# A change to a kernel

A Trainium2 kernel in raw Bass. Each change is traced through the code before it is run; then its result is given, and at the end why.

## The inputs

From the reference program:

~~~python
kernel_name = 'mk_flamingo_gated_d2_seqx_r4_0a4cf0'
~~~

The reference program's inputs, by name, type and shape:

~~~text
x: float32 [2, 1024, 256]
ctx_1024: float32 [2, 77, 256]
mask_BxS2_bf0: bool [2, 77]
g_xattn: float32 [2]
g_ffn: float32 [2]
L0_xattn_Wq: float32 [256, 256]
L0_xattn_bq: float32 [256]
L0_xattn_Wk: float32 [256, 256]
L0_xattn_bk: float32 [256]
L0_xattn_Wv: float32 [256, 256]
L0_xattn_bv: float32 [256]
L0_ffn_w_gate: float32 [768, 256]
L0_ffn_w_up: float32 [768, 256]
L0_ffn_w_down: float32 [256, 768]
L1_xattn_Wq: float32 [256, 256]
L1_xattn_bq: float32 [256]
L1_xattn_Wk: float32 [256, 256]
L1_xattn_bk: float32 [256]
L1_xattn_Wv: float32 [256, 256]
L1_xattn_bv: float32 [256]
L1_xattn_Wo: float32 [256, 256]
L1_xattn_bo: float32 [256]
L1_xattn_logit_scale: float32 [16]
L1_xattn_bias_table: float32 [257, 16]
L1_ffn_w_red: float32 [256, 16]
L1_ffn_wg: float32 [8, 16]
L1_ffn_W1: float32 [8, 256, 512]
L1_ffn_b1: float32 [8, 512]
L1_ffn_W2: float32 [8, 512, 256]
L1_ffn_b2: float32 [8, 256]
~~~

## The kernel

This version passes the check below. Parts that the changes do not touch are left out, as marked.

~~~python
import numpy as np
import concourse.bass as bass
from concourse import mybir
from contextlib import ExitStack
F32 = mybir.dt.float32
BF16 = mybir.dt.bfloat16
I16 = mybir.dt.int16
I32 = mybir.dt.int32
U8 = mybir.dt.uint8
ALU = mybir.AluOpType
ACT = mybir.ActivationFunctionType
AX = mybir.AxisListType
ds = bass.ds
P = 128
NB, S, D = 2, 1024, 256
NT = NB * S // P
TB = S // P
KEYS = 77
CH = D // P
H, HD = 16, 16
# ... lines 21 to 24 left out
VE = 2 * HD
F = 768
FJ = F // P
BLK = 32
QB = 512
NQB = NB * S // QB
HB = QB // 2
E, HID, G = 8, 512, 16
HJ = HID // P
NS = NT + E - 1
NP = NS // 2
# ... lines 36 to 43 stand in the diff
QMAX = 32767.0
# ... lines 45 to 50 stand in the diff
        self.ld_x = sem("ld_x")
        self.ld_x1 = sem("ld_x1")
# ... lines 53 to 56 left out
        self.ld_const = sem("ld_const")
        self.ld_w1 = sem("ld_w1")
# ... lines 59 to 65 stand in the diff
        self.ctxT_ps = sem("ctxT_ps")
        self.ctxT_sb = sem("ctxT_sb")
# ... lines 68 to 73 left out
        self.v0_ps = sem("v0_ps")
# ... lines 75 to 96 stand in the diff
        self.wstep_sb = sem("wstep_sb")
# ... lines 98 to 102 left out
        self.mv_a = sem("mv_a")
# ... lines 104 to 111 stand in the diff
        self.yT_ps = sem("yT_ps")
# ... lines 113 to 121 left out
        self.rstd_b = sem("rstd_b")
# ... lines 123 to 147 stand in the diff
        self.dn_ps = sem("dn_ps")
# ... lines 149 to 173 left out
        self.rstd_d = sem("rstd_d")
# ... lines 175 to 180 left out
        self.lx_sb = sem("lx_sb")
# ... lines 182 to 191 stand in the diff
        self.h_ps = sem("h_ps")
# ... lines 193 to 198 left out
        self.rows_out0 = sem("rows_out0")
        self.rows_out1 = sem("rows_out1")
# ... lines 201 to 204 left out
        self.pool_past = sem("pool_past")
class Chain:
    def __init__(self, eng, sem):
        self.eng, self.sem, self.base, self.n = eng, sem, 0, 0
# ... lines 209 to 212 left out
    def link(self, ins):
        self.eng.wait_ge(self.sem, self.mark(ins))
    def enter(self, i, per):
        self.done, self.per = self.base + self.n, per
        self.base, self.n = self.done + i * per, 0
    def leave(self, times):
        assert self.n == self.per, (self.n, self.per)
        self.base, self.n = self.done + times * self.per, 0
def flamingo_kernel(nc, a, out):
    ctx = ExitStack()
    with ctx:
        def sb(name, shape, dt=F32):
            return ctx.enter_context(nc.sbuf_tensor(name, shape, dt))
        def sem(name):
# ... lines 227 to 236 stand in the diff
        TMP = sb("tmp", [P, 6144])
# ... lines 238 to 240 left out
        def part(reg, off, shape, dt=F32):
            n = int(np.prod(shape[1:]))
            words = n if dt in (F32, I32) else n // 2
            v = reg[0:shape[0], off:off + words]
            if dt != F32:
                v = v.bitcast(dt)
            if len(shape) == 3:
                v = v.rearrange("p (a b) -> p a b", a=shape[1])
            if len(shape) == 4:
                v = v.rearrange("p (a b c) -> p a b c", a=shape[1], b=shape[2])
            return v
        ident = sb("ident", [P, P])
# ... lines 253 to 255 left out
        before = sb("before", [P, P], BF16)
        headof = sb("headof", [P, 8])
        expand = part(BIGU, 10880, [H, D])
# ... lines 259 to 269 stand in the diff
        CTX = part(BIGU, 8192, [KEYS, NB, D])
        WK0 = part(BIGU, 0, [P, CH, D])
# ... lines 272 to 302 left out
        amY = sb("amY", [P, NT])
        amG = sb("amG", [P, NQB * FJ])
        amU = sb("amU", [P, NQB * FJ])
        amZ = sb("amZ", [P, 2 * NQB])
        amP = sb("amP", [P, 2 * NQB])
        sc = sb("scalars", [P, 32])
# ... lines 309 to 314 left out
        WK1 = part(BIGU, 9280, [P, CH, D])
        WV1 = part(BIGU, 9792, [P, CH, D])
# ... lines 317 to 320 left out
        bv1 = part(BIGU, 10304, [1, D])
# ... lines 322 to 329 left out
        KBD = sb("k_blockdiag", [P, NB * CH * 8, KEYS])
        V1 = sb("v1", [KEYS, NB * H, VE])
# ... lines 332 to 350 left out
        WRT = part(BIGU, 11168, [G, D])
        wg = sb("wg", [E, G])
        wg2 = sb("wg2", [E, G])
        wgn = sb("wgn", [E, G])
        wss = sb("wss", [E, 3])
        WGNT = sb("wgnT", [G, E])
        GM = sb("gm", [P, CH, 32])
# ... lines 358 to 366 left out
        LM = sb("lm", [P, NT])
# ... lines 368 to 371 left out
        cnt_i = sb("cnt_i", [P, E], I32)
        tiles_e = sb("tiles_e", [P, E])
# ... lines 374 to 380 stand in the diff
        eslot = sb("eslot", [P, NS])
        EXPS = sb("exp_of_slot", [P, NS], I32)
        YW = YT[:, :, :].rearrange("p a b -> p (a b)")
        rb = [part(BIGG, 8192, [P, NP + 1, ROW]), part(BIGU, 8192, [P, NP, ROW])]
        ys = part(YW, 0, [P, 2, D])
        ysT = part(YW, 512, [P, 2, D])
        hb = part(YW, 1024, [P, 2, HID])
# ... lines 388 to 394 stand in the diff
            return t // TB * TB + (t - NEAR) % TB
# ... lines 396 to 400 left out
        def _(sp):
# ... lines 402 to 405 left out
            def row(v):
# ... lines 407 to 424 left out
            sp.dma_start(WK1, chunks(a["L1_xattn_Wk"])).then_inc(s.ld_l1, 16)
            sp.dma_start(WV1, chunks(a["L1_xattn_Wv"])).then_inc(s.ld_l1, 16)
# ... lines 427 to 430 left out
            sp.dma_start(bv1, row(a["L1_xattn_bv"])).then_inc(s.ld_l1, 16)
            sp.dma_start(bo1[:, :], row(a["L1_xattn_bo"]).to_broadcast([P, D])).then_inc(s.ld_l1, 16)
            sp.dma_start(ls[:, :], a["L1_xattn_logit_scale"].rearrange("(h a) -> h a", a=1)).then_inc(s.ld_l1, 16)
            mask = a["mask_BxS2_bf0"].rearrange("b k -> (b k)").rearrange("(a n) -> a n", a=1)
            sp.dma_start(keep8[:, :], mask.to_broadcast([P, NB * KEYS])).then_inc(s.ld_l1, 16)
            sp.dma_start(mrow8[:, :], mask).then_inc(s.ld_l1, 16)
            sp.dma_start(WR, chunks(a["L1_ffn_w_red"])).then_inc(s.ld_l1, 16)
# ... lines 438 to 446 stand in the diff
            sp.dma_start(CM[0:1, :, :], mask16).then_inc(s.ld_const, 16)
# ... lines 448 to 462 left out
                         a["L1_ffn_W2"].rearrange("e (c p) h -> p e c h", p=P)).then_inc(s.ld_w2, 16)
# ... lines 464 to 475 stand in the diff
            c.link(pool.memset(ident[:, :], 0.0))
            c.link(pool.memset(ones[:, :], 1.0))
            c.link(pool.affine_select(out=ident[:, :], in_=ident[:, :], compare_op=ALU.not_equal, fill=1.0,
                                      base=0, pattern=[[-1, P]], channel_multiplier=1))
            pool.tensor_copy(onesb[:, :], ones[:, :])
            c.link(pool.memset(flipb[:, :], 0.0))
            c.link(pool.affine_select(out=flipb[:, :], in_=flipb[:, :], compare_op=ALU.not_equal, fill=1.0,
                                      base=-(P - 1), pattern=[[1, P]], channel_multiplier=1))
# ... lines 484 to 487 left out
            c.link(pool.affine_select(out=headof[:, :], in_=ones[:, 0:8], compare_op=ALU.is_ge, fill=0.0,
                                      base=0, pattern=[[-HD, 8]], channel_multiplier=1))
            c.link(pool.affine_select(out=headof[:, :], in_=headof[:, :], compare_op=ALU.is_ge, fill=0.0,
                                      base=HD - 1, pattern=[[HD, 8]], channel_multiplier=-1))
            c.link(pool.memset(expand, 1.0))
            c.link(pool.affine_select(out=expand, in_=expand, compare_op=ALU.is_ge, fill=0.0,
                                      base=0, pattern=[[1, D]], channel_multiplier=-HD))
            c.link(pool.affine_select(out=expand, in_=expand, compare_op=ALU.is_ge, fill=0.0,
                                      base=HD - 1, pattern=[[-1, D]], channel_multiplier=HD))
            c.link(pool.affine_select(out=before[:, :], in_=onesb[:, :], compare_op=ALU.is_gt, fill=0.0,
                                      base=0, pattern=[[1, P]], channel_multiplier=-1))
# ... lines 499 to 512 stand in the diff
                c.link(pool.tensor_scalar(ve[:, :], mv[:, :, 1], EPS, None, ALU.add))
                pool.tensor_tensor(rstd[:, :], ve[:, :], mhalf[:, 0:4], ALU.pow).then_inc(done, 1)
            def rstds_of(a, b, ready, done, n):
                pool.wait_ge(ready, n)
                c.link(pool.tensor_scalar(ve4[:, a:b], mv4[:, a:b, 1], EPS, None, ALU.add))
                pool.tensor_tensor(rstd4[:, a:b], ve4[:, a:b], mhalf[:, a:b], ALU.pow).then_inc(done, 1)
            def quantised(n, part_):
                b = slice(48 * n, 48 * (n + 1))
                if part_ == 0:
# ... lines 522 to 524 left out
                    pool.tensor_tensor(WNI, WN[:, b, :], wrec[:, b].unsqueeze(2).to_broadcast([P, 48, BLK]),
                                       ALU.mult).then_inc(s.wsteps_sb, 1)
                else:
                    pool.wait_ge(s.wround_sb, n + 1)
                    (pool.tensor_tensor(WN[:, b, :], WNI, wscale[:, b].unsqueeze(2).to_broadcast([P, 48, BLK]),
                                              ALU.mult)).then_inc(s.wq_sb, 1)
            for b in range(NB):
                rstds_of(b * TB, (b + 1) * TB, s.mv_a, s.rstd_a, (b + 1) * TB)
            for g in range(NT // 4):
# ... lines 534 to 536 left out
                if g < 3:
# ... lines 538 to 548 stand in the diff
                pool.tensor_copy(mask16[:, b, :].rearrange("p (h k) -> p h k", h=H),
                                 mrow3[:, b, :].unsqueeze(1).to_broadcast([1, H, KEYS]))
# ... lines 551 to 559 left out
            c.link(pool.tensor_copy(ext[:, 0:MAXD - 1], tabT[:, 0:1].to_broadcast([H, MAXD - 1])))
# ... lines 561 to 567 stand in the diff
                for ci in range(CH):
                    n = (b * CH + ci) * 8
                    last = pool.tensor_tensor(KBD[:, n:n + 8, :],
# ... lines 571 to 579 stand in the diff
            c.leave(NT // 4)
            pool.wait_ge(s.wo_sb, 1)
            pool.wait_ge(s.y_c, NT)
            pool.tensor_tensor(X[:, :, 0:D], X[:, :, 0:D], bo1[:, :].unsqueeze(1).to_broadcast([P, NT, D]),
                               ALU.add).then_inc(s.bo_added, 1)
            for n in range(NEAR):
                pool.wait_ge(s.ld_near, 16 * (n + 1))
                for k in range(3):
                    ins = pool.tensor_copy(BN[:, 3 * n + k, :], bstage)
                    if k < 2:
                        c.link(ins)
                        c.link(pool.tensor_tensor(bstage, bstage, BN[:, 3 * n + k, :], ALU.subtract))
                ins.then_inc(s.near_sb, 1)
# ... lines 593 to 614 stand in the diff
        def _(act):
            c = Chain(act, s.act_step)
            def copy(out_, in_, ready, n, done, **k):
                act.wait_ge(ready, n)
                act.activation(out_, in_, ACT.Copy, **k).then_inc(done, 1)
            act.wait_ge(s.consts, 1)
            act.wait_ge(s.ld_l0, 16 * 9)
            act.activation(tg[:, :], gates[:, :], ACT.Tanh).then_inc(s.tg_sb, 1)
# ... lines 623 to 658 left out
            for g in range(3):
                copy(FW[:, (3 + g) * 512:(4 + g) * 512], pb[g], s.wT_ps, g + 1, s.wT_sb)
# ... lines 661 to 667 stand in the diff
                    copy(GT[:, j, ds(q * QB, QB)], pb[j], s.gu_ps, FJ * q + j + 1, s.gu_sb)
# ... lines 669 to 678 stand in the diff
            act.wait_ge(s.scal_g, 1)
            with act.Fori(0, NQB) as q:
                c.enter(q, 2)
                for h in range(2):
# ... lines 683 to 686 left out
                    act.activation(sig[:, h, :], ng[:, h, :], ACT.Sigmoid, scale=sc[:, 12:13]).then_inc(s.sig_done, 1)
# ... lines 688 to 754 left out
            for g in range(NT // 4 + 1):
# ... lines 756 to 760 left out
                if g:
                    if g > 2:
                        act.wait_ge(s.lg_ps, g - 2)
# ... lines 764 to 771 stand in the diff
                copy(ysT[:, u, :], pb[u][:, 0:D], s.ysT_ps, 2 * i + u + 1, s.ysT_sb)
            def gelu(u, i):
# ... lines 774 to 785 stand in the diff
                gelu(0, i)
                for u in nxt:
                    transposed(u, i + 1)
                if len(now) > 1:
# ... lines 790 to 796 stand in the diff
            step(NP, (0,), (), ())
        @block.vector
        def _(dve):
            c = Chain(dve, s.dve_step)
            def stats(tiles, ready, after=None):
                if after is not None:
                    dve.wait_ge(*after)
                    dve.sem_inc(s.dve_past, 1)
                marks = [c.mark(dve.bn_stats(stat[:, u, :], x)) for u, x in enumerate(tiles)]
                dve.wait_ge(s.dve_step, marks[3])
                dve.sem_inc(s.dve_past, 1)
                for u in range(4):
                    dve.bn_aggr(mv[:, u, :], stat[:, u, :]).then_inc(ready, 1)
# ... lines 810 to 828 left out
            def y_in(g):
                for t in range(4 * g, 4 * g + 4):
                    if g:
                        dve.wait_ge(s.yT_ps, t - 3)
                    dve.tensor_scalar(ya[:, t % 4, :], X[:, t, 0:D], mv4[:, t, 0:1], rstd4[:, t:t + 1],
                                      ALU.subtract, ALU.mult).then_inc(s.y_a, 1)
            def y2_in(g):
                dve.wait_ge(s.rstd_b, g + 1)
                for u in range(4):
                    if g:
                        dve.wait_ge(s.y2T_ps, 4 * g + u - 3)
                    normalise(u, y2a[:, u, :], X[:, 4 * g + u, 0:D]).then_inc(s.y_b, 1)
# ... lines 841 to 847 left out
            for ci in range(CH):
# ... lines 849 to 856 stand in the diff
            dve.wait_ge(s.ld_ffn, 16 * 3)
            for g in range(NT // 4):
# ... lines 859 to 871 left out
                for u in range(4):
                    x = X[:, 4 * g + u, 0:D]
                    dve.wait_ge(s.o0_ps, 4 * g + u + 1)
                    dve.scalar_tensor_tensor(x, pb[4 + u][:, 0:D], rden[:, u:u + 1], x,
                                             ALU.mult, ALU.add).then_inc(s.x1_done, 1)
# ... lines 877 to 880 left out
            def step_of(k, amax, unit):
# ... lines 882 to 884 left out
                else:
                    scalar(k, amax, ALU.mult, unit)
                    scalar(k, sc[:, k:k + 1], ALU.mult, 1.0 / QMAX, ALU.max, TINY)
# ... lines 888 to 895 stand in the diff
                dve.tensor_scalar(YT[:, :, q * QB:(q + 1) * QB], YT[:, :, q * QB:(q + 1) * QB], sc[:, 11:12], MAGIC,
                                  ALU.mult, ALU.add).then_inc(s.tq_y, 1)
            dve.wait_ge(s.els_sb, 1)
            dve.tensor_scalar(hscale[:, :], els[:, :], 4.0, HD ** -0.5, ALU.min, ALU.mult).then_inc(s.hsc_sb, 1)
            c.link(dve.tensor_tensor(wg2[:, :], wg[:, :], wg[:, :], ALU.mult))
            dve.tensor_reduce(wss[:, 0:1], wg2[:, :], AX.X, ALU.add).then_inc(s.wss_sb, 1)
# ... lines 902 to 904 left out
            dve.tensor_scalar(bo1[:, :], bo1[:, :], tg[:, 1:2], None, ALU.mult).then_inc(s.wo_sb, 1)
            with dve.Fori(0, NQB) as q:
                c.enter(q, FJ)
                for j in range(FJ):
                    dve.wait_ge(s.gu_sb, FJ + FJ * q + j + 1)
                    c.mark(dve.tensor_reduce(amG[:, ds(FJ * q + j, 1)], GT[:, j, ds(q * QB, QB)], AX.X, ALU.max,
# ... lines 911 to 920 stand in the diff
                                         bk1[:, ci:ci + 1], cscale[:, ci:ci + 1], ALU.add, ALU.mult))
            dve.tensor_tensor(K1T[:, :, :], K1T[:, :, :], keep.unsqueeze(1).to_broadcast([P, CH, NB * KEYS]),
                              ALU.mult).then_inc(s.k1_sb, 1)
            dve.wait_ge(s.wnorm_sb, 1)
# ... lines 925 to 931 stand in the diff
            def half(h):
# ... lines 933 to 937 left out
            def gated(q, h, mark):
                dve.wait_ge(s.dve_step, mark)
                dve.scalar_tensor_tensor(GT[:, half(h), ds(q * QB, QB)], sig[:, h, :].rearrange("p (j n) -> p j n", j=3),
                                         MAGIC / U16, ng[:, h, :].rearrange("p (j n) -> p j n", j=3),
                                         ALU.subtract, ALU.mult).then_inc(s.z_done, 1)
# ... lines 943 to 951 left out
            with dve.Fori(0, NQB) as q:
# ... lines 953 to 959 left out
                largest_up(q, 1)
# ... lines 961 to 973 stand in the diff
            with dve.Fori(0, NQB) as q:
                c.enter(q, 2)
                for h in range(2):
                    dve.wait_ge(s.nzu_done, 2 * q + h + 1)
                    dve.tensor_tensor(GT[:, half(h), ds(q * QB, QB)], nz[:, h, :].rearrange("p (j n) -> p j n", j=3),
                                      nu[:, h, :].rearrange("p (j n) -> p j n", j=3), ALU.mult).then_inc(s.p_done, 1)
                for h in range(2):
                    dve.wait_ge(s.p_done, 2 + 2 * q + h + 1)
                    c.mark(dve.tensor_reduce(amP[:, ds(2 * q + h, 1)], GT[:, half(h), ds(q * QB, QB)], AX.XY, ALU.max,
# ... lines 983 to 990 stand in the diff
                dve.tensor_scalar(b, b, sc[:, 20:21], MAGIC, ALU.mult, ALU.add).then_inc(s.tq_p, 1)
            scalar(21, sc[:, 19:20], ALU.mult, tg[:, 2:3])
            with dve.Fori(0, NT // 4) as i:
                c.enter(i, 4)
                t = 4 * i
                for u in range(4):
                    dve.wait_ge(s.dn_ps, t + u + 1)
                    dve.scalar_tensor_tensor(rows(t + u), pb[u][:, 0:D], sc[:, 21:22], rows(t + u),
                                             ALU.mult, ALU.add).then_inc(s.x2_done, 1)
# ... lines 1000 to 1054 left out
            def router_in(a, b):
                for p in range(a, b):
                    t = tile_at(p)
                    dve.wait_ge(s.rstd_d, 1 if p < TB else 2 if p < NT - NEAR else 3)
                    if p >= 4:
# ... lines 1060 to 1072 stand in the diff
            dve.tensor_copy(LGB[:, :, NEAR:TB, :], lg[:, :, 0:TB - NEAR, 0:E])
            c.link(dve.tensor_copy(LGB[:, :, 0:NEAR, :], lg[:, :, TB - NEAR:TB, 0:E]))
            c.link(dve.tensor_reduce(LM[:, :], LG, AX.X, ALU.max))
            LMB = LM[:, :].unsqueeze(2).to_broadcast([P, NT, E])
            dve.tensor_tensor(LX, LG, LMB, ALU.subtract).then_inc(s.lx_sb, 1)
# ... lines 1078 to 1081 left out
            dve.tensor_copy(OHB[:, :, :], OH).then_inc(s.oh_sb, 1)
# ... lines 1083 to 1089 stand in the diff
            c.link(dve.tensor_scalar(cnt_i[:, :], cnt_i[:, :], 7, None, ALU.arith_shift_right))
# ... lines 1091 to 1095 left out
            c.link(dve.tensor_tensor(CUM, pb[0][:, 0:NT * E].rearrange("p (t e) -> p t e", e=E),
# ... lines 1097 to 1108 stand in the diff
                e = dve.value_load(EXPS[0:1, ds(2 * i + u, 1)], min_val=0, max_val=E - 1)
                dve.wait_ge(s.h_ps, 2 * i + u + 1)
                dve.tensor_tensor(hb[:, u, :], pb[2 + u], B1[:, ds(e * HID, HID)], ALU.add).then_inc(s.hb_sb, 1)
# ... lines 1112 to 1114 left out
            def result(u, i, first=False):
                row = rb[u][:, ds(i, 1), :].rearrange("p a c -> p (a c)")
# ... lines 1117 to 1126 stand in the diff
                    bias1(u, i)
                for u in prev:
                    result(u, i - 1, first)
# ... lines 1130 to 1137 stand in the diff
            c.leave(1)
# ... lines 1139 to 1147 left out
        def _(pe):
            def mm(out_, lhsT, rhs, first, last):
                return pe.matmul(out_, lhsT=lhsT, rhs=rhs, start=first, stop=last)
# ... lines 1151 to 1162 left out
            def keysT(ps, w, done):
                for dj in range(CH):
                    for ci in range(CH):
                        ins = mm(ps[:, dj * NB * KEYS:(dj + 1) * NB * KEYS], w[:, ci, dj * P:(dj + 1) * P],
                                 CTXT[:, ci, :], ci == 0, ci == CH - 1)
                ins.then_inc(done, 1)
            def values(ps, w, bias, done):
                for b in range(NB):
                    for ci in range(CH):
                        mm(ps[0:KEYS, b * D:(b + 1) * D], CTXT[:, ci, b * KEYS:(b + 1) * KEYS], w[:, ci, :], ci == 0, False)
                    ins = mm(ps[0:KEYS, b * D:(b + 1) * D], ones[0:1, 0:KEYS], bias, False, True)
                ins.then_inc(done, 1)
# ... lines 1175 to 1237 left out
            def layer1_operands():
# ... lines 1239 to 1245 left out
                pe.wait_ge(s.pool_consts, 1)
# ... lines 1247 to 1265 stand in the diff
            for n, w in enumerate((WGT, WUT)):
# ... lines 1267 to 1417 left out
            for t in range(NT - 1):
                n = NT - 1 - t
# ... lines 1420 to 1426 stand in the diff
            W1f = W1.rearrange("p n h -> p (n h)")
# ... lines 1428 to 1487 left out
~~~

## The check

Each version is built for the chip and then run in the instruction-level simulator with its race detector on. The run must end, and the outputs must be finite and agree with the reference within bounds. A version can fail by a data race, a semaphore race, a deadlock, NaN or inf, wrong values, a read of memory that it has not written, or a refusal by the build. The simulator fills memory that was never written with NaN and refuses most reads of bytes that still belong to an earlier tile.

## Change 1, to the kernel above

~~~diff
--- before.py
+++ after.py
@@ -36,8 +36,9 @@
 MAXD = 128
 NEAR = 2
 EXT = NEAR * P + KEYS - 1
-ROW = D + 4
-NMR, RSTD, COEF, IDC = D, D + 1, D + 2, D + 3
+ROW = D + 2
+NMR, RSTD = D, D + 1
+KINDS = 5
 EPS = 1e-5
 MAGIC = 1.5 * 2.0 ** 23
 U16 = 2.0 ** 16
@@ -45,6 +46,10 @@
 TINY = 1e-12
 NEG = -(2.0 ** 126)
 NOWHERE = 1 << 20
+GATHERS = (1, 1, 2, 4, 4, 4, 4, 3)
+AHEAD = 12
+MX, MG, MZ, MU, MP = 1, 2, 3, 4, 5
+CSC, K1, V1S, WRT_, WGT_, GMS = 1, 2, 3, 4, 5, 6
 class Signals:
     def __init__(self, sem):
         self.ld_l0 = sem("ld_l0")
@@ -59,7 +64,6 @@
         self.ld_w2 = sem("ld_w2")
         self.ld_b1 = sem("ld_b1")
         self.ld_b2 = sem("ld_b2")
-        self.pads_written = sem("pads_written")
         self.ext_stored = sem("ext_stored")
         self.consts = sem("consts")
         self.pool_consts = sem("pool_consts")
@@ -75,22 +79,17 @@
         self.v0_sb = sem("v0_sb")
         self.els_sb = sem("els_sb")
         self.hsc_sb = sem("hsc_sb")
-        self.csc_ps = sem("csc_ps")
-        self.k1_ps = sem("k1_ps")
+        self.l1_ps = sem("l1_ps")
         self.csc_sb = sem("csc_sb")
         self.k1_sb = sem("k1_sb")
-        self.v1_ps = sem("v1_ps")
         self.v1_sb = sem("v1_sb")
         self.kbd_sb = sem("kbd_sb")
         self.ext_sb = sem("ext_sb")
-        self.wrT_ps = sem("wrT_ps")
         self.wrT_sb = sem("wrT_sb")
         self.wss_sb = sem("wss_sb")
         self.wnorm_sb = sem("wnorm_sb")
         self.wgn_sb = sem("wgn_sb")
-        self.wgT_ps = sem("wgT_ps")
         self.wgT_sb = sem("wgT_sb")
-        self.gm_ps = sem("gm_ps")
         self.gm_sb = sem("gm_sb")
         self.tg_sb = sem("tg_sb")
         self.wo_sb = sem("wo_sb")
@@ -104,8 +103,6 @@
         self.rstd_a = sem("rstd_a")
         self.keep_sb = sem("keep_sb")
         self.slots_sb = sem("slots_sb")
-        self.am_u = sem("am_u")
-        self.ar_u = sem("ar_u")
         self.wn_sb = sem("wn_sb")
         self.scal_u = sem("scal_u")
         self.y_a = sem("y_a")
@@ -123,25 +120,19 @@
         self.y_b = sem("y_b")
         self.y2T_ps = sem("y2T_ps")
         self.y2T_sb = sem("y2T_sb")
-        self.ax_sb = sem("ax_sb")
-        self.ar_x = sem("ar_x")
+        self.am_sb = sem("am_sb")
+        self.ar_sb = sem("ar_sb")
         self.scal_x = sem("scal_x")
         self.tq_y = sem("tq_y")
         self.nq = sem("nq")
         self.gu_ps = sem("gu_ps")
         self.gu_sb = sem("gu_sb")
-        self.am_g = sem("am_g")
-        self.ar_g = sem("ar_g")
         self.scal_g = sem("scal_g")
         self.sig_done = sem("sig_done")
         self.z_done = sem("z_done")
-        self.am_z = sem("am_z")
-        self.ar_z = sem("ar_z")
         self.scal_z = sem("scal_z")
         self.nzu_done = sem("nzu_done")
         self.p_done = sem("p_done")
-        self.am_p = sem("am_p")
-        self.ar_p = sem("ar_p")
         self.scal_p = sem("scal_p")
         self.tq_p = sem("tq_p")
         self.no_done = sem("no_done")
@@ -182,10 +173,17 @@
         self.ex_sb = sem("ex_sb")
         self.oh_sb = sem("oh_sb")
         self.cnt_ps = sem("cnt_ps")
-        self.pos_sb = sem("pos_sb")
-        self.scattered = sem("scattered")
-        self.rows_in = sem("rows_in")
-        self.more_rows_in = sem("more_rows_in")
+        self.ln_row = sem("ln_row")
+        self.row_stored0 = sem("row_stored0")
+        self.row_stored1 = sem("row_stored1")
+        self.row_stored2 = sem("row_stored2")
+        self.coef_sb = sem("coef_sb")
+        self.vals_sb = sem("vals_sb")
+        self.place_sb = sem("place_sb")
+        self.at_row_sb = sem("at_row_sb")
+        self.owner_ps = sem("owner_ps")
+        self.owner_sb = sem("owner_sb")
+        self.gathered = [sem(f"gathered{n}") for n in range(len(GATHERS))]
         self.ys_sb = sem("ys_sb")
         self.ysT_ps = sem("ysT_ps")
         self.ysT_sb = sem("ysT_sb")
@@ -227,10 +225,9 @@
             return ctx.enter_context(nc.semaphore(name))
         bank = [ctx.enter_context(nc.psum_tensor(f"bank{i}", [P, 512], F32)) for i in range(8)]
         pb = [b[:, :] for b in bank]
-        rows_d = nc.dram_tensor("sorted_rows", [NS * P, ROW], F32).ap()
+        rows_d = nc.dram_tensor("token_rows", [NT * P, ROW], F32).ap()
         ext_d = nc.dram_tensor("bias_by_distance", [H, EXT], F32).ap()
         X = sb("x_rows", [P, NT, ROW])
-        XI = X[:, :, :].bitcast(I32)
         YT = sb("yT", [P, CH, NB * S])
         BIGG = sb("big_g", [P, FJ * NB * S])
         BIGU = sb("big_u", [P, FJ * NB * S])
@@ -259,11 +256,17 @@
         mhalf = sb("mhalf", [P, NT])
         half = sb("half", [E, 1])
         warm = sb("warm", [1, 1])
-        ids = sb("ids", [P, NT], I32)
+        lane_i = part(BIGG, 4608, [P, P], I32)
+        lane = sb("lane", [P, P], BF16)
+        turn_i = part(BIGG, 4864, [P, NT], I32)
+        self_i = part(BIGG, 4896, [P, NT], I32)
+        vals = sb("vals", [P, NT, KINDS], BF16)
+        rest = sb("rest", [P, NT])
         earlier = sb("earlier", [P, E, E])
-        slot_i = part(BIGG, 4608, [P, NS, E - 1], I32)
+        slot_i = part(BIGG, 4928, [P, NS, E - 1], I32)
         slot = sb("slot", [P, NS, E - 1])
-        rank_i = part(BIGG, 4800, [P, E], I32)
+        nth = sb("nth", [P, NS])
+        rank_i = part(BIGG, 5120, [P, E], I32)
         rank = sb("rank", [P, E])
         gates = sb("gates", [P, 4])
         tg = sb("tg", [P, 4])
@@ -374,7 +377,20 @@
         start_e = sb("start_e", [P, E])
         start128 = sb("start128", [P, E])
         pos_i = sb("pos_i", [P, NT], I32)
-        rid = sb("row_ids", [P, 2], I32)
+        rem_i = sb("rem_i", [P, NT], I32)
+        rem = sb("rem", [P, NT], BF16)
+        quo = sb("quo", [P, NT])
+        coef = sb("coef", [P, NT])
+        IN_SLOT = part(BIGU, 8832, [P, NT, NS])
+        PLACE = part(BIGU, 9216, [P, NT, KINDS * NS], BF16)
+        AT_ROW = part(BIGU, 10240, [P, NT, P], BF16)
+        KW = KBD[:, :, :].rearrange("p n k -> p (n k)")
+        owner = part(KW, 0, [P, KINDS, NS])
+        tok = part(KW, 128, [P, NS])
+        gone = part(KW, 160, [P, NS])
+        gid = part(KW, 192, [P, NS], I32)
+        sid = part(KW, 224, [P, NS], I32)
+        coef_s = part(KW, 256, [P, NS])
         mv4 = sb("mv4", [P, NT, 2])
         ve4 = sb("ve4", [P, NT])
         rstd4 = sb("rstd4", [P, NT])
@@ -388,7 +404,6 @@
         hT = part(YW, 2048, [P, 2, HID])
         res = part(YW, 3072, [P, 2, D])
         ob = part(YW, 3584, [P, 2, D])
-        pad = part(BIGG, 4864, [P, ROW])
         NPB = TB // 2
         FAR = NPB - NEAR // 2
         def position(t):
@@ -438,9 +453,6 @@
             sp.dma_start(wg[:, :], a["L1_ffn_wg"]).then_inc(s.ld_l1, 16)
             sp.dma_start(tab0[:, :], a["L1_xattn_bias_table"][0:1, :]).then_inc(s.ld_l1, 16)
             sp.dma_start(tabT, a["L1_xattn_bias_table"].rearrange("r h -> h r"), allow_slow_non_contiguous=True).then_inc(s.ld_ext, 16)
-            sp.wait_ge(s.pool_consts, 1)
-            sp.dma_start(rows_d.rearrange("(t p) c -> p t c", p=P),
-                         pad.unsqueeze(1).to_broadcast([P, NS, ROW])).then_inc(s.pads_written, 16)
             sp.wait_ge(s.ext_sb, 1)
             sp.dma_start(ext_d, ext).then_inc(s.ext_stored, 16)
             sp.wait_ge(s.const_sb, 1)
@@ -464,12 +476,12 @@
             sp.dma_start(B1, row(a["L1_ffn_b1"].rearrange("e h -> (e h)")).to_broadcast([P, E * HID])).then_inc(s.ld_b1, 16)
             sp.wait_ge(s.x3_done, NT)
             sp.dma_start(B2, row(a["L1_ffn_b2"].rearrange("e h -> (e h)")).to_broadcast([P, E * D])).then_inc(s.ld_b2, 16)
-            sp.wait_ge(s.scattered, 16 * NT)
             rows_t = rows_d.rearrange("(t p) c -> p t c", p=P)
-            for u in range(2):
-                sp.dma_start(rb[u][:, 0, :], rows_t[:, u, :]).then_inc(s.rows_in, 16)
-            for u in range(2):
-                sp.dma_start(rb[u][:, 1:, :], rows_t[:, 2 + u::2, :]).then_inc(s.more_rows_in, 16)
+            sp.wait_ge(s.ln_row, 1)
+            sp.dma_start(rows_t[:, 0:TB, :], X[:, 0:TB, :]).then_inc(s.row_stored0, 16)
+            sp.dma_start(rows_t[:, TB + NEAR:NT, :], X[:, TB + NEAR:NT, :]).then_inc(s.row_stored1, 16)
+            sp.wait_ge(s.ln_row, 2)
+            sp.dma_start(rows_t[:, TB:TB + NEAR, :], X[:, TB:TB + NEAR, :]).then_inc(s.row_stored2, 16)
         @block.gpsimd
         def _(pool):
             c = Chain(pool, s.pool_step)
@@ -499,14 +511,17 @@
             c.link(pool.affine_select(out=earlier[:, :, :], in_=ones[:, 0:E * E].rearrange("p (a b) -> p a b", a=E),
                                       compare_op=ALU.is_gt, fill=0.0, base=0, pattern=[[1, E], [-1, E]],
                                       channel_multiplier=0))
-            c.link(pool.iota(ids[:, :], pattern=[[P, NT]], base=0, channel_multiplier=1))
+            c.link(pool.iota(lane_i, pattern=[[1, P]], base=0, channel_multiplier=0))
+            c.link(pool.iota(turn_i, pattern=[[1, NT]], base=1, channel_multiplier=0))
+            c.link(pool.iota(self_i, pattern=[[0, NT]], base=0, channel_multiplier=1))
             c.link(pool.iota(slot_i, pattern=[[1, NS], [0, E - 1]], base=0, channel_multiplier=0))
             c.link(pool.iota(rank_i, pattern=[[-1, E]], base=E, channel_multiplier=0))
             pool.tensor_copy(slot[:, :, :], slot_i)
-            pool.tensor_copy(rank[:, :], rank_i)
-            c.link(pool.memset(pad, 0.0))
-            pool.iota(pad[:, IDC:IDC + 1].bitcast(I32), pattern=[[0, 1]], base=NOWHERE,
-                      channel_multiplier=0).then_inc(s.pool_consts, 1)
+            pool.tensor_copy(nth[:, :], slot_i[:, :, 0])
+            pool.tensor_copy(lane[:, :], lane_i)
+            pool.tensor_copy(vals[:, :, 0], turn_i)
+            pool.tensor_copy(vals[:, :, 1], self_i)
+            pool.tensor_copy(rank[:, :], rank_i).then_inc(s.pool_consts, 1)
             def rstds(t, mv_ready, done, per):
                 pool.wait_ge(mv_ready, t + 4)
                 pool.sem_inc(s.pool_past, 1)
@@ -538,11 +553,12 @@
                     quantised(g, 0)
             pool.wait_ge(s.ld_l1, 16 * 14)
             pool.tensor_scalar(keep, keep8[:, :], -1.0, 1.0, ALU.mult, ALU.add).then_inc(s.keep_sb, 1)
-            def all_max(k, ready, done):
-                pool.wait_ge(ready, 1)
+            def all_max(n):
+                pool.wait_ge(s.am_sb, n)
+                k = 2 * (n - 1)
                 pool.partition_all_reduce(sc[:, k + 1:k + 2], sc[:, k:k + 1], P,
-                                          bass.bass_isa.ReduceOp.max).then_inc(done, 1)
-            all_max(0, s.ax_sb, s.ar_x)
+                                          bass.bass_isa.ReduceOp.max).then_inc(s.ar_sb, 1)
+            all_max(MX)
             c.link(pool.tensor_scalar(mrow, mrow8[:, :], NEG, None, ALU.mult))
             mrow3 = mrow.rearrange("p (b k) -> p b k", b=NB)
             for b in range(NB):
@@ -561,7 +577,7 @@
             pool.tensor_copy(ext[:, MAXD - 1:EXT], tabT[:, 0:EXT - MAXD + 1]).then_inc(s.ext_sb, 1)
             pool.wait_ge(s.wss_sb, 1)
             pool.tensor_tensor(wss[:, 1:2], wss[:, 0:1], half[:, :], ALU.pow).then_inc(s.wnorm_sb, 1)
-            all_max(2, s.am_g, s.ar_g)
+            all_max(MG)
             pool.wait_ge(s.k1_sb, 1)
             K1B = K1T[:, :, :].rearrange("p c (b k) -> p c b k", b=NB)
             for b in range(NB):
@@ -571,9 +587,9 @@
                                               K1B[:, ci, b, :].unsqueeze(1).to_broadcast([P, 8, KEYS]),
                                               headof[:, :].unsqueeze(2).to_broadcast([P, 8, KEYS]), ALU.mult)
             last.then_inc(s.kbd_sb, 1)
-            all_max(4, s.am_z, s.ar_z)
-            all_max(6, s.am_u, s.ar_u)
-            all_max(8, s.am_p, s.ar_p)
+            all_max(MZ)
+            all_max(MU)
+            all_max(MP)
             with pool.Fori(0, NT // 4) as i:
                 c.enter(i, 1)
                 rstds(4 * i, s.mv_c, s.rstd_c, 1)
@@ -593,22 +609,32 @@
             rstds_of(0, TB, s.mv_d, s.rstd_d, TB)
             rstds_of(TB + NEAR, NT, s.mv_d, s.rstd_d, NT - NEAR)
             rstds_of(TB, TB + NEAR, s.mv_d, s.rstd_d, NT)
-            pool.wait_ge(s.pads_written, 16)
-            pool.wait_ge(s.pos_sb, 1)
-            for t in range(NT):
-                pool.indirect_dma_start(rows_d, bass.IndirectOffsetOnAxis(pos_i[:, t:t + 1], 0),
-                                        X[:, t, :], None).then_inc(s.scattered, 16)
-            def rows_out(u, t):
+            pool.wait_ge(s.coef_sb, 1)
+            c.link(pool.tensor_copy(vals[:, :, 2], coef[:, :]))
+            c.link(pool.tensor_tensor(rest[:, :], coef[:, :], vals[:, :, 2], ALU.subtract))
+            c.link(pool.tensor_copy(vals[:, :, 3], rest[:, :]))
+            c.link(pool.tensor_tensor(rest[:, :], rest[:, :], vals[:, :, 3], ALU.subtract))
+            pool.tensor_copy(vals[:, :, 4], rest[:, :]).then_inc(s.vals_sb, 1)
+            chunk = [n for n, k in enumerate(GATHERS) for _ in range(k)]
+            def gather(t):
+                pool.indirect_dma_start(rb[t % 2][:, t // 2, :], None, rows_d,
+                                        bass.IndirectOffsetOnAxis(gid[:, t:t + 1], 0)).then_inc(s.gathered[chunk[t]], 16)
+            def rows_out(t):
                 pool.wait_ge(s.res_sb, 2 + t + 1)
-                pool.sem_inc(s.pool_past, 1)
                 pool.indirect_dma_start(out.rearrange("b s d -> (b s) d"),
-                                        bass.IndirectOffsetOnAxis(rid[:, u:u + 1], 0),
-                                        res[:, u, :], None, bounds_check=NB * S - 1,
-                                        oob_is_err=False).then_inc(s.rows_out0 if u == 0 else s.rows_out1, 16)
-            with pool.Fori(0, NS // 2) as i:
-                rows_out(0, 2 * i)
-                rows_out(1, 2 * i + 1)
-            rows_out(0, NS - 1)
+                                        bass.IndirectOffsetOnAxis(sid[:, t:t + 1], 0),
+                                        res[:, t % 2, :], None, bounds_check=NB * S - 1,
+                                        oob_is_err=False).then_inc(s.rows_out0 if t % 2 == 0 else s.rows_out1, 16)
+            pool.wait_ge(s.row_stored0, 16)
+            pool.wait_ge(s.row_stored1, 16)
+            pool.wait_ge(s.row_stored2, 16)
+            pool.wait_ge(s.owner_sb, 1)
+            for t in range(AHEAD):
+                gather(t)
+            for t in range(NS):
+                rows_out(t)
+                if t + AHEAD < NS:
+                    gather(t + AHEAD)
             pool.wait_ge(s.rows_out0, 16 * (NS // 2 + 1))
             pool.wait_ge(s.rows_out1, 16 * (NS // 2))
         @block.scalar
@@ -661,7 +687,7 @@
             for q in range(NQB):
                 copy(YT[:, :, q * QB:(q + 1) * QB], YT[:, :, q * QB:(q + 1) * QB], s.tq_y, q + 1, s.nq, bias=-MAGIC)
             act.sem_inc(s.gu_sb, FJ)
-            act.wait_ge(s.pads_written, 16)
+            act.wait_ge(s.pool_consts, 1)
             act.wait_ge(s.wq_sb, 3)
             with act.Fori(0, NQB) as q:
                 for j in range(FJ):
@@ -669,10 +695,10 @@
             for g in range(6):
                 w = g if g < 3 else g + 3
                 copy(FW[:, w * 512:(w + 1) * 512], pb[(2, 3, 4)[g % 3]], s.wT_ps, 3 + g + 1, s.wT_sb)
-            copy(V1[:, :, 0:HD], pb[7][0:KEYS, :].rearrange("p (n d) -> p n d", d=HD), s.v1_ps, 1, s.v1_sb)
-            copy(WRT, pb[0][0:G, 0:D], s.wrT_ps, 1, s.wrT_sb)
-            copy(WGNT[:, :], pb[0][0:G, D:D + E], s.wgT_ps, 1, s.wgT_sb)
-            copy(GM[:, :, 0:E], pb[1][:, 0:CH * E].rearrange("p (c e) -> p c e", c=CH), s.gm_ps, 1, s.gm_sb)
+            copy(V1[:, :, 0:HD], pb[7][0:KEYS, :].rearrange("p (n d) -> p n d", d=HD), s.l1_ps, V1S, s.v1_sb)
+            copy(WRT, pb[0][0:G, 0:D], s.l1_ps, WRT_, s.wrT_sb)
+            copy(WGNT[:, :], pb[0][0:G, D:D + E], s.l1_ps, WGT_, s.wgT_sb)
+            copy(GM[:, :, 0:E], pb[1][:, 0:CH * E].rearrange("p (c e) -> p c e", c=CH), s.l1_ps, GMS, s.gm_sb)
             act.activation(warm[:, :], warm[:, :], ACT.Sigmoid)
             act.wait_ge(s.ld_const, 16 * 7)
             act.wait_ge(s.ext_stored, 16)
@@ -764,8 +790,12 @@
                     copy(lT[:, (g - 1) % 2, :], pb[4 + (g - 1) % 2][:, 0:P], s.lT_ps, g, s.lT_sb)
             act.wait_ge(s.lx_sb, 1)
             act.activation(LX, LX, ACT.Exp).then_inc(s.ex_sb, 1)
+            firsts = [sum(GATHERS[:n]) for n in range(len(GATHERS))]
             def normalised(u, i):
-                row = rb[u][:, ds(i, 1), :].rearrange("p a c -> p (a c)")
+                if 2 * i + u in firsts:
+                    n = firsts.index(2 * i + u)
+                    act.wait_ge(s.gathered[n], 16 * GATHERS[n])
+                row = rb[u][:, i, :]
                 act.activation(ys[:, u, :], row[:, 0:D], ACT.Identity, scale=row[:, RSTD:RSTD + 1],
                                bias=row[:, NMR:NMR + 1]).then_inc(s.ys_sb, 1)
             def transposed(u, i):
@@ -774,12 +804,10 @@
                 act.wait_ge(s.hb_sb, 2 * i + u + 1)
                 act.activation(hb[:, u, :], hb[:, u, :], ACT.Gelu).then_inc(s.gelu_sb, 1)
             act.activation(warm[:, :], warm[:, :], ACT.Gelu)
-            act.wait_ge(s.rows_in, 16 * 2)
             for u in range(2):
                 normalised(u, 0)
             for u in range(2):
                 transposed(u, 0)
-            act.wait_ge(s.more_rows_in, 16 * 2)
             for u in range(2):
                 normalised(u, 1)
             def step(i, now, nxt, nxt2):
@@ -790,7 +818,7 @@
                     gelu(1, i)
                 for u in nxt2:
                     normalised(u, i + 2)
-            with act.Fori(0, NP - 2) as i:
+            for i in range(NP - 2):
                 step(i, (0, 1), (0, 1), (0, 1))
             step(NP - 2, (0, 1), (0, 1), (0,))
             step(NP - 1, (0, 1), (0,), ())
@@ -849,8 +877,6 @@
                 ins = dve.tensor_scalar(K0T[:, ci, :], pb[2][:, ci * NB * KEYS:(ci + 1) * NB * KEYS],
                                         bk0[:, ci:ci + 1], D ** -0.5, ALU.add, ALU.mult)
             ins.then_inc(s.k0_sb, 1)
-            dve.wait_ge(s.pool_consts, 1)
-            dve.tensor_copy(XI[:, :, IDC], ids[:, :])
             dve.wait_ge(s.rstd_a, 1)
             y_in(0)
             moments0(1)
@@ -888,8 +914,8 @@
                     c.link(dve.reciprocal(sc[:, k + 1:k + 2], sc[:, k:k + 1]))
                     scalar(k + 1, sc[:, k + 1:k + 2], ALU.mult, unit)
             dve.wait_ge(s.dve_step, c.base + c.n)
-            dve.tensor_reduce(sc[:, 0:1], amY[:, :], AX.X, ALU.max).then_inc(s.ax_sb, 1)
-            dve.wait_ge(s.ar_x, 1)
+            dve.tensor_reduce(sc[:, 0:1], amY[:, :], AX.X, ALU.max).then_inc(s.am_sb, 1)
+            dve.wait_ge(s.ar_sb, MX)
             step_of(10, sc[:, 1:2], None)
             dve.wait_ge(s.y2T_sb, NT)
             for q in range(NQB):
@@ -911,10 +937,10 @@
                                              apply_absolute_value=True))
             c.leave(NQB)
             dve.wait_ge(s.dve_step, c.base)
-            dve.tensor_reduce(sc[:, 2:3], amG[:, :], AX.X, ALU.max).then_inc(s.am_g, 1)
-            dve.wait_ge(s.csc_ps, 1)
+            dve.tensor_reduce(sc[:, 2:3], amG[:, :], AX.X, ALU.max).then_inc(s.am_sb, 1)
+            dve.wait_ge(s.l1_ps, CSC)
             c.link(dve.tensor_copy(cscale[:, :], pb[5][:, 0:CH]))
-            dve.wait_ge(s.k1_ps, 1)
+            dve.wait_ge(s.l1_ps, K1)
             dve.wait_ge(s.keep_sb, 1)
             for ci in range(CH):
                 c.link(dve.tensor_scalar(K1T[:, ci, :], pb[6][:, ci * NB * KEYS:(ci + 1) * NB * KEYS],
@@ -925,7 +951,7 @@
             c.link(dve.tensor_scalar(wss[:, 1:2], wss[:, 1:2], 1e-4, None, ALU.max))
             c.link(dve.reciprocal(wss[:, 2:3], wss[:, 1:2]))
             dve.tensor_scalar(wgn[:, :], wg[:, :], wss[:, 2:3], None, ALU.mult).then_inc(s.wgn_sb, 1)
-            dve.wait_ge(s.ar_g, 1)
+            dve.wait_ge(s.ar_sb, MG)
             step_of(12, sc[:, 3:4], sc[:, 10:11])
             dve.sem_inc(s.z_done, 2)
             dve.sem_inc(s.scal_g, 1)
@@ -961,13 +987,13 @@
                 largest_gated(q, 1)
             c.leave(NQB)
             dve.wait_ge(s.dve_step, c.base)
-            dve.tensor_reduce(sc[:, 4:5], amZ[:, :], AX.X, ALU.max).then_inc(s.am_z, 1)
-            dve.tensor_reduce(sc[:, 6:7], amU[:, :], AX.X, ALU.max).then_inc(s.am_u, 1)
-            dve.wait_ge(s.ar_z, 1)
+            dve.tensor_reduce(sc[:, 4:5], amZ[:, :], AX.X, ALU.max).then_inc(s.am_sb, 1)
+            dve.tensor_reduce(sc[:, 6:7], amU[:, :], AX.X, ALU.max).then_inc(s.am_sb, 1)
+            dve.wait_ge(s.ar_sb, MZ)
             dve.sem_inc(s.p_done, 2)
             step_of(14, sc[:, 5:6], sc[:, 12:13])
             dve.sem_inc(s.scal_z, 1)
-            dve.wait_ge(s.ar_u, 1)
+            dve.wait_ge(s.ar_sb, MU)
             step_of(16, sc[:, 7:8], sc[:, 10:11])
             dve.sem_inc(s.scal_u, 1)
             scalar(18, sc[:, 14:15], ALU.mult, sc[:, 16:17])
@@ -983,8 +1009,8 @@
                                              apply_absolute_value=True))
             c.leave(NQB)
             dve.wait_ge(s.dve_step, c.base)
-            dve.tensor_reduce(sc[:, 8:9], amP[:, :], AX.X, ALU.max).then_inc(s.am_p, 1)
-            dve.wait_ge(s.ar_p, 1)
+            dve.tensor_reduce(sc[:, 8:9], amP[:, :], AX.X, ALU.max).then_inc(s.am_sb, 1)
+            dve.wait_ge(s.ar_sb, MP)
             step_of(19, sc[:, 9:10], sc[:, 18:19])
             with dve.Fori(0, 2 * NQB) as q:
                 b = GT[:, :, ds(q * HB, HB)]
@@ -1060,13 +1086,21 @@
                         dve.wait_ge(s.y4T_ps, p - 3)
                     dve.tensor_scalar(y4[:, p % 4, :], X[:, t, 0:D], mv4[:, t, 0:1], rstd4[:, t:t + 1],
                                       ALU.subtract, ALU.mult).then_inc(s.y_d, 1)
+            def ln_rows(a, b):
+                dve.tensor_copy(X[:, a:b, RSTD], rstd4[:, a:b])
+                return dve.scalar_tensor_tensor(X[:, a:b, NMR], mv4[:, a:b, 0], -1.0, rstd4[:, a:b],
+                                                ALU.mult, ALU.mult)
             dve.wait_ge(s.near_sb, NEAR)
             router_in(0, 4)
             residual(NT - 2, (NB - 1) * TB, 1)
             moments(NT - 2, (NB - 1) * TB)
-            router_in(4, NT)
-            dve.tensor_copy(X[:, :, RSTD], rstd4[:, :])
-            dve.scalar_tensor_tensor(X[:, :, NMR], mv4[:, :, 0], -1.0, rstd4[:, :], ALU.mult, ALU.mult)
+            dve.wait_ge(s.rstd_d, 2)
+            ln_rows(0, TB)
+            ln_rows(TB + NEAR, NT).then_inc(s.ln_row, 1)
+            router_in(4, NT - NEAR)
+            dve.wait_ge(s.rstd_d, 3)
+            ln_rows(TB, TB + NEAR).then_inc(s.ln_row, 1)
+            router_in(NT - NEAR, NT)
             dve.wait_ge(s.lg_ps, NT // 4)
             lg = pb[6][:, 0:NT * 32].rearrange("p (b t e) -> p b t e", b=NB, t=TB)
             LGB = LG.rearrange("p (b t) e -> p b t e", b=NB)
@@ -1083,7 +1117,7 @@
             dve.wait_ge(s.ex_sb, 1)
             c.link(dve.tensor_reduce(LM[:, :], LX, AX.X, ALU.add))
             c.link(dve.reciprocal(LM[:, :], LM[:, :]))
-            dve.tensor_scalar(X[:, :, COEF], LM[:, :], tg[:, 3:4], None, ALU.mult)
+            dve.tensor_scalar(coef[:, :], LM[:, :], tg[:, 3:4], None, ALU.mult).then_inc(s.coef_sb, 1)
             dve.wait_ge(s.cnt_ps, 1)
             c.link(dve.tensor_reduce(tot[:, :], pb[1][:, 0:NT * E].rearrange("p (t e) -> p e t", e=E), AX.X, ALU.add))
             c.link(dve.tensor_scalar(cnt_i[:, :], tot[:, :], float(P - 1), None, ALU.add))
@@ -1097,12 +1131,35 @@
                                      start128[:, :].unsqueeze(1).to_broadcast([P, NT, E]), ALU.add))
             c.link(dve.tensor_tensor(CUM, CUM, OH, ALU.mult))
             c.link(dve.tensor_reduce(LM[:, :], CUM, AX.X, ALU.add))
-            dve.tensor_copy(pos_i[:, :], LM[:, :]).then_inc(s.pos_sb, 1)
+            c.link(dve.tensor_copy(pos_i[:, :], LM[:, :]))
+            c.link(dve.tensor_scalar(rem_i[:, :], pos_i[:, :], P - 1, None, ALU.bitwise_and))
+            c.link(dve.tensor_scalar(pos_i[:, :], pos_i[:, :], 7, None, ALU.arith_shift_right))
+            c.link(dve.tensor_copy(rem[:, :], rem_i[:, :]))
+            c.link(dve.tensor_copy(quo[:, :], pos_i[:, :]))
+            c.link(dve.tensor_tensor(IN_SLOT, nth[:, :].unsqueeze(1).to_broadcast([P, NT, NS]),
+                                     quo[:, :].unsqueeze(2).to_broadcast([P, NT, NS]), ALU.is_equal))
+            dve.wait_ge(s.vals_sb, 1)
+            dve.tensor_tensor(PLACE.rearrange("p t (k n) -> p t k n", k=KINDS),
+                              IN_SLOT.unsqueeze(2).to_broadcast([P, NT, KINDS, NS]),
+                              vals[:, :, :].unsqueeze(3).to_broadcast([P, NT, KINDS, NS]),
+                              ALU.mult).then_inc(s.place_sb, 1)
+            for g in range(NT // 4):
+                dve.tensor_tensor(AT_ROW[:, 4 * g:4 * g + 4, :], lane[:, :].unsqueeze(1).to_broadcast([P, 4, P]),
+                                  rem[:, 4 * g:4 * g + 4].unsqueeze(2).to_broadcast([P, 4, P]),
+                                  ALU.is_equal).then_inc(s.at_row_sb, 1)
             c.link(dve.tensor_tensor(slot[:, :, :], slot[:, :, :],
                                      start_e[:, 1:E].unsqueeze(1).to_broadcast([P, NS, E - 1]), ALU.is_ge))
             c.link(dve.tensor_reduce(eslot[:, :], slot[:, :, :], AX.X, ALU.add))
             dve.tensor_copy(EXPS[:, :], eslot[:, :]).then_inc(s.slots_sb, 1)
             dve.wait_ge(s.slots_sb, 1)
+            dve.wait_ge(s.owner_ps, 1)
+            c.link(dve.tensor_copy(owner, pb[7][:, 0:KINDS * NS].rearrange("p (k n) -> p k n", k=KINDS)))
+            c.link(dve.scalar_tensor_tensor(tok, owner[:, 0, :], float(P), owner[:, 1, :], ALU.mult, ALU.add))
+            dve.tensor_scalar(gid, tok, -float(P), 0.0, ALU.add, ALU.max)
+            c.link(dve.tensor_scalar(gone, tok, 0.0, float(NOWHERE), ALU.is_equal, ALU.mult))
+            dve.scalar_tensor_tensor(sid, tok, -float(P), gone, ALU.add, ALU.add).then_inc(s.owner_sb, 1)
+            c.link(dve.tensor_tensor(coef_s, owner[:, 2, :], owner[:, 3, :], ALU.add))
+            c.link(dve.tensor_tensor(coef_s, coef_s, owner[:, 4, :], ALU.add))
             dve.wait_ge(s.ld_b1, 16)
             dve.wait_ge(s.ld_b2, 16)
             def bias1(u, i):
@@ -1117,10 +1174,9 @@
                 e = dve.value_load(EXPS[0:1, ds(2 * i + u, 1)], min_val=0, max_val=E - 1)
                 if not first:
                     dve.wait_ge(s.rows_out0 if u == 0 else s.rows_out1, 16 * i)
-                dve.tensor_copy(rid[:, u:u + 1], row[:, IDC:IDC + 1].bitcast(I32))
                 dve.wait_ge(s.eo_ps, 2 * i + u + 1)
                 c.link(dve.tensor_tensor(ob[:, u, :], pb[6 + u][:, 0:D], B2[:, ds(e * D, D)], ALU.add))
-                dve.scalar_tensor_tensor(res[:, u, :], ob[:, u, :], row[:, COEF:COEF + 1], row[:, 0:D],
+                dve.scalar_tensor_tensor(res[:, u, :], ob[:, u, :], coef_s[:, ds(2 * i + u, 1)], row[:, 0:D],
                                          ALU.mult, ALU.add).then_inc(s.res_sb, 1)
             def step(i, now, prev, first=False):
                 for u in now:
@@ -1130,8 +1186,6 @@
                 for u in now:
                     hidden(u, i)
             dve.sem_inc(s.res_sb, 2)
-            dve.wait_ge(s.rows_in, 16 * 2)
-            dve.wait_ge(s.more_rows_in, 16 * 2)
             step(0, (0, 1), ())
             c.enter(0, 2)
             step(1, (0, 1), (0, 1), True)
@@ -1247,19 +1301,19 @@
                 pe.wait_ge(s.hsc_sb, 1)
                 for ci in range(CH):
                     ins = mm(pb[5][:, ci:ci + 1], expand[:, ci * P:(ci + 1) * P], hscale[:, :], True, True)
-                ins.then_inc(s.csc_ps, 1)
-                keysT(pb[6], WK1, s.k1_ps)
-                values(pb[7], WV1, bv1, s.v1_ps)
+                ins.then_inc(s.l1_ps, 1)
+                keysT(pb[6], WK1, s.l1_ps)
+                values(pb[7], WV1, bv1, s.l1_ps)
                 for ci in range(CH):
                     ins = pe.transpose(pb[0][0:G, ci * P:(ci + 1) * P], WR[:, ci, :], ident[:, :])
-                ins.then_inc(s.wrT_ps, 1)
+                ins.then_inc(s.l1_ps, 1)
                 pe.wait_ge(s.wgn_sb, 1)
                 pe.wait_ge(s.wrT_sb, 1)
-                pe.transpose(pb[0][0:G, D:D + E], wgn[:, :], ident[0:E, 0:E]).then_inc(s.wgT_ps, 1)
+                pe.transpose(pb[0][0:G, D:D + E], wgn[:, :], ident[0:E, 0:E]).then_inc(s.l1_ps, 1)
                 pe.wait_ge(s.wgT_sb, 1)
                 for ci in range(CH):
                     ins = mm(pb[1][:, ci * E:(ci + 1) * E], WRT[:, ci * P:(ci + 1) * P], WGNT[:, :], True, True)
-                ins.then_inc(s.gm_ps, 1)
+                ins.then_inc(s.l1_ps, 1)
                 pe.wait_ge(s.gm_sb, 1)
                 pe.wait_ge(s.k1_sb, 1)
                 pe.wait_ge(s.wT_sb, 9)
@@ -1420,7 +1474,11 @@
                 ins = mm(pb[0][:, (t + 1) * E:NT * E].rearrange("p (t e) -> p t e", e=E), onesb[:, :],
                          OHB[:, t:t + 1, :].to_broadcast([P, n, E]), False, t == NT - 2)
             ins.then_inc(s.cnt_ps, 1)
-            pe.wait_ge(s.pos_sb, 1)
+            pe.wait_ge(s.place_sb, 1)
+            for t in range(NT):
+                pe.wait_ge(s.at_row_sb, t // 4 + 1)
+                ins = mm(pb[7][:, 0:KINDS * NS], AT_ROW[:, t, :], PLACE[:, t, :], t == 0, t == NT - 1)
+            ins.then_inc(s.owner_ps, 1)
             pe.wait_ge(s.slots_sb, 1)
             pe.wait_ge(s.ld_w1, 16)
             pe.wait_ge(s.ld_w2, 16)
~~~

### Trace

1. Inventory, in diff order.
   - ROW becomes 258. COEF and IDC go; KINDS=5, GATHERS, AHEAD=12 and level names appear.
   - Semaphores: `l1_ps`, `am_sb`, `ar_sb` merge older ones. pads, pos, scatter and rows_in go; ln_row, row_stored0-2, coef, vals, place, at_row, owner and gathered[8] come.
   - DRAM `rows_d` is now [2048, 258] in token order.
   - New constants lane, vals, nth, with staging at BIGG 4608-5128.
   - IN_SLOT, PLACE, AT_ROW lie in BIGU; owner, tok, gid, sid, coef_s lie in KBD's bytes.
   - SP stores X rows. Pool gathers them by `gid` and scatters results by `sid`, both unrolled. ACT waits on the gather groups. DVE builds one-hots; PE accumulates them in bank 7.

2. Semaphore budget. Removed: pads_written, six layer-1 names, ten max names and four sorting names, 21 in all. Added: l1_ps, two max names, ln_row, three row_stored, coef, vals, place, at_row, owner_ps, owner_sb and eight gathered: 1+2+1+3+6+8 = 21. The count is unchanged, so the semaphore limit is not newly approached.

3. Can a merged wait be met by the wrong increment? `l1_ps` is incremented only by PE, in the order csc, keysT, values, WR transpose, wgn transpose, GM: levels 1 to 6, matching CSC..GMS. The Trainium skill's TensorE page has matmuls complete in program order. `am_sb` comes only from DVE: sc 0, 2, 4, 6, 8 as levels 1-5. `all_max(n)` reads column 2(n-1), the same columns. `ar_sb` comes only from Pool in the order MX, MG, MZ, MU, MP. Each level names one increment.

4. Staging under BIGG. lane_i 4608-4736, turn_i 4864-4880, self_i 4896-4912, slot_i 4928+161=5089, rank_i 5120-5128: no overlap. All iotas are linked before the copies. ACT later overwrites this area through GT; its old wait on pads_written is now `act.wait_ge(s.pool_consts, 1)`, carried by the final rank copy, the last reader. Owners of other BIGG words up to 5128 are partly left out.

5. Removed waits. DVE loses its pool_consts wait, yet reads slot, nth, lane, rank later. It waits `rstd_a` first, an increment from a later Pool instruction. Each Q7 core runs its share in order and completion needs all eight, so the earlier copies have finished.

6. Row columns. `ln_rows` writes RSTD, then NMR with an increment; DVE is a FIFO, and the increment on the last instruction follows the copy. Ranges 0:8, 10:16 and 8:10 cover all 16 tiles. DVE waits rstd_d 2 then 3, matching Pool's calls (0,8), (10,16), (8,10). Pool needs mv_d NT for the third, and `moments(NT - 2, ...)` is issued before. No cycle. SP's first two stores follow ln_row 1 and the last ln_row 2. X's own columns come from residuals, and SP already waited `x3_done` NT. The stored row therefore has all 258 columns written.

7. One-hot arithmetic. pos up to 23*128: rem = pos & 127, quo = pos >> 7, with links between; rem_i is taken before the in-place shift. vals 0 is t+1 ≤ 16 and vals 1 is p ≤ 127, both exact in bf16; coef is split over three bf16 parts with a link after each but the last, which raises vals_sb. Matmul: AT_ROW[tokens, 128] against PLACE[tokens, 115] gives [row, kind*23+slot], 115 columns in one bank, start at t==0. One token per cell, so sums are exact. tok = 128(t+1)+p, and tok-128 is the DRAM row. A pad has tok 0: gid = max(-128, 0) = 0, a valid row; sid = -128 + 2^20, above 2047, so its write is dropped. Token 0 has tok 128, hence is not mistaken for a pad.

8. Operand legality. The PLACE instruction has three free dims: IN_SLOT [23,16],[0,5],[1,23]; the skill's scalar-operand page gives tensor_tensor three 3-D patterns, beside the partition count. It fits if those are free dims; vals and PLACE collapse further. Bitwise_and acts on I32 with immediate 127, the same form as the existing integer shift. Both matmul operands are bf16. `coef_s[:, ds(...)]` is a dynamic [P,1] scalar, as the old COEF column was.

9. Overlap in BIGU. rb[1] spans 8192 to 8192+11*258=11030. IN_SLOT is 8832-9200, PLACE 9216-10136, AT_ROW 10240-11264. Do odd gathers overwrite them too early? Pool waits `owner_sb`, which DVE raises after `owner_ps`, which PE raises after its sixteenth read; IN_SLOT was read before place_sb. Closed. AT_ROW also covers WRT's start 11168, read by PE only for GM, long before cnt_ps. rb[0] ends at 8192+3096=11288, inside 12288. LG, LX, CUM placements are left out.

10. KBD reuse: owner ends at 115, then tok 128, gone 160, gid 192, sid 224, coef_s 256, each 23 wide; KBD has 2464 words. Its PE readers precede owner_ps. gid is written before sid on the same queue, so owner_sb covers both. coef_s is linked before any result.

11. Bank 7 is next written by PE as eo for u=1. That needs gelu of hb, and DVE's bias1 comes after the owner copy. Ordered. Earlier readers of bank 7 are mostly in omitted lines; those on DVE are ordered by place_sb.

12. Gather groups. GATHERS sums to 23; firsts = 0,1,2,4,8,12,16,20. ACT visits t in order and waits the full 16*count, the only sound level when nothing orders the DMAs that share a semaphore. First trips: t=0..3 take groups 0, 1, 2. Middle: t=12 is normalised at the end of step 4; gathers 12-15 follow rows_out(0..3), needing results 0..3, which DVE issues by step 2. Last: t=20 at step 8 needs rows_out(8..10), results in DVE steps 5 and 6; t=22 uses rb[0] index 11 of 12. No deadlock.

13. DVE's `row[:, 0:D]` lost its rows_in wait. It is reached after `eo_ps`, which comes from PE, after ysT, after ACT's normalised read, after the gather wait. For t=3, group 2 was fully awaited at t=2. The order is transitive.

14. Result buffers: result(u,i) waits rows_out at 16*i, and only one scatter per parity is in flight. Final waits 16*12 and 16*11 match 12 even and 11 odd tiles. Each slot writes distinct tokens.

15. Space: X shrinks 128 B, ids and rid go (72 B), and new tensors add about 796 B: net near 600 B. The total cannot be formed from printed lines.

16. Weighing. No fault is met on any printed schedule. Riskiest access: odd gathers landing on PLACE and AT_ROW, closed by `pool.wait_ge(s.owner_sb, 1)`. Residual doubt is the three-free-dim PLACE operand and unseen placements. The forecast is a pass.

Verdict before the run: it passes the check (chance of passing: 79 in 100).

### Result

The version passed the check. It also gave the right result on a Trainium2 chip.

## Why change 1 passed

A near version deadlocked:

~~~text
DeadlockException: Deadlock detected!
simulate(): machine quiescent with 21 timeline(s) still parked — deadlock:
  core 0 I-1353: parked on SemWait { wait: SyncWait { sync_type: semaphore, id: 235, ant_name: Some("gathered4"), wait_mode: sem_ge_imm, wait_value: Some(112), wait_reg: None }, receive_overhead_ns: 8 }
  core 0 I-358: parked on SemWait { wait: SyncWait { sync_type: semaphore, id: 246, ant_name: Some("res_sb"), wait_mode: sem_ge_imm, wait_value: Some(7), wait_reg: None }, receive_overhead_ns: 8 }
[cut]
~~~

From that version to this one:

~~~diff
--- before.py
+++ after.py
@@ -47,6 +47,6 @@
 NEG = -(2.0 ** 126)
 NOWHERE = 1 << 20
-GATHERS = (1, 1, 2, 4, 7, 8)
-AHEAD = 8
+GATHERS = (1, 1, 2, 4, 4, 4, 4, 3)
+AHEAD = 12
 MX, MG, MZ, MU, MP = 1, 2, 3, 4, 5
 CSC, K1, V1S, WRT_, WGT_, GMS = 1, 2, 3, 4, 5, 6
~~~

The riskiest place is the cycle between gathers, results and the normalising wait. Pool issues `gather(t + AHEAD)` only after `rows_out(t)`, which waits `res_sb` at `2 + t + 1`; ACT waits for a whole group at its first tile.

The near version had `GATHERS = (1, 1, 2, 4, 7, 8)` and `AHEAD = 8`. Group 4 held tiles 8 to 14, so its wait was 16*7 = 112, the parked value on `gathered4`. ACT meets it for tile 8 at the end of step 2. Tile 14's gather follows `rows_out(6)`, which needs `res_sb` 9. The other parked wait that the message prints, `res_sb` 7, is the value that `rows_out(4)` waits for: gathers 8 to 11 were issued, 12 to 14 never. The message does not spell out the links from ACT back to result 4, and part of the PE code is left out, so that stretch is likely.

Here group 4 is tiles 8 to 11, all issued before any `rows_out`. Group 5 is met at step 4 and needs results through 3, group 6 at step 6 through 7, group 7 at step 8 through 10. The near run had results through 3 when ACT stood at step 2, so each later group keeps slack.

The rule comes from the code: a group's last gather must not depend on a result that lies behind ACT's wait for that group.

The trace in hindsight. The forecast was right. Step 12 decided it: it sums the groups to 23, finds the firsts 0, 1, 2, 4, 8, 12, 16, 20, and ties tile 12 to results 0 to 3 and tile 20 to `rows_out(8..10)`. Those numbers recount correctly. Step 12 did not trace tile 16, whose group's last gather follows `rows_out(7)`; that also holds. Step 16 picked the BIGU overlap as riskiest, while the near run shows the grouping to be tighter. The build settles the doubt of step 8 about the PLACE operand, and the chip result agrees. Steps 4, 9, 10 and 11 rested partly on left-out placements and PE lines.

To carry over. When prefetches are issued only after results come back and the consumer waits for a whole group on one semaphore, find the last prefetch of each group and check that the result it waits for can finish before the consumer reaches that group's wait.
